# A change to a kernel

A Trainium2 kernel in raw Bass. Each change is traced through the code before it is run; then its result is given, and at the end why.

## The inputs

From the reference program:

~~~python
kernel_name = 'mk_vit_tower_cls_d1_tok_img1024_r4_43019d'
~~~

The reference program's inputs, by name, type and shape:

~~~text
x: float32 [64, 3, 224, 224]
cls_tok: float32 [1, 1, 256]
L0_tok_W: float32 [256, 768]
L0_tok_b: float32 [256]
L0_attn_w_qkv: float32 [768, 256]
L0_attn_w_out: float32 [256, 256]
L0_attn_b_out: float32 [256]
L0_ffn_W1: float32 [4, 256, 1024]
L0_ffn_b1: float32 [4, 1024]
L0_ffn_W2: float32 [4, 1024, 256]
L0_ffn_b2: float32 [4, 256]
L0_ffn_Wu: float32 [256, 1]
L0_ffn_bu: float32 [1]
~~~

## The kernel

This version passes the check below. Parts that the changes do not touch are left out, as marked.

~~~python
from contextlib import ExitStack
import concourse.bass as bass
from concourse import mybir
F32 = mybir.dt.float32
ACT = mybir.ActivationFunctionType
ALU = mybir.AluOpType
AX = mybir.AxisListType
P = 128
EPS = 1e-5
LN3 = 1.0986122886681098
def vit_block(nc, xT, cls_tok, w_tok, b_tok, pos, w_qk, w_v, w_o, b_o, w1, b1, w2, b2, wu, bu,
              ident_in, head_mask_in, class_mask_in, out):
    B, _, KT, SP_ = xT.shape
    D = w_tok.shape[2]
    DK = D // P
    H, HD = 16, D // 16
    S = SP_ - 1
    HB = SP_ // 2
    E, _, _, F = w1.shape
    FB = F // P
    PAIRS = B // 2
    N = 2 * S
    NPAD = N + 2
    GP = 200
    UNITS = E * FB
    rows_of = (HB, S - HB)
    LAST = PAIRS - 1
    with ExitStack() as ctx:
        def sb(name, shape):
            return ctx.enter_context(nc.sbuf_tensor(name, shape, F32))
        def sem(name):
            return ctx.enter_context(nc.semaphore(name))
# ... lines 33 to 38 stand in the diff
        wv = sb("wv", [P, DK, D])
        wo = sb("wo", [P, DK, D])
        w1s = sb("w1s", [P, E, DK, F])
        w2s = sb("w2s", [P, E, FB, D])
# ... lines 43 to 50 left out
        bub = sb("bub", [P, 1])
        x = sb("x", [P, 2, KT, SP_])
        h = sb("h", [P, 2, DK, N])
        hc = sb("hc", [P, DK, N])
# ... lines 55 to 64 stand in the diff
        att = sb("att", [P, DK, N])
        den = sb("den", [P, S])
        rden = sb("rden", [P, S])
        h2 = sb("h2", [P, 2, DK, NPAD])
        xn2 = sb("xn2", [P, 2, DK, N])
        carrier = sb("carrier", [P, 1])
        zb = sb("zb", [P, 2 * GP])
        ez = sb("ez", [P, 2 * GP])
        u = sb("u", [P, E - 1, 2 * GP])
        w_e = sb("w_e", [P, E * (2 * GP + 1)])
        hT = sb("hT", [P, 4, N])
        yw = sb("yw", [P, DK, N])
# ... lines 77 to 88 stand in the diff
        w_in = sem("w_in")
        ffn_in = sem("ffn_in")
        x_in = sem("x_in")
        rows_out = [sem(f"rows_out{i}") for i in range(2)]
        pool_const = sem("pool_const")
        prep = sem("prep")
# ... lines 95 to 106 left out
        ht_ready = sem("ht_ready")
        rstd_ready = sem("rstd_ready")
        xn_ready = sem("xn_ready")
        q_done = sem("q_done")
# ... lines 111 to 118 stand in the diff
        low_ready = sem("low_ready")
        lowT_done = sem("lowT_done")
        q_max_ready = sem("q_max_ready")
        gap_done = sem("gap_done")
# ... lines 123 to 159 left out
        rows_ready = sem("rows_ready")
        def at(pair, per, k):
            return pair * per + k
        def token_rows(pair, img, b):
            first = pair * 2 * S + img * S + b * HB
# ... lines 165 to 167 left out
        def bank(piece, pair):
            return ps[:, home(piece, pair), :]
        def wait(eng, s, value):
            if value > 0:
                eng.wait_ge(s, value)
# ... lines 173 to 177 left out
        def padded(flat):
            return flat.rearrange("p (a s) -> p a s", a=2)[:, :, 0:S]
# ... lines 180 to 186 left out
        def weighed(b, a):
            return ps[:, Y1 if b == 0 else U0 + weigh_turn(a) % 2, :]
        def block_of(pair, k):
            return k // 4, k // 2 % 2, k % 2
        def low_block(f, k):
            first = home("low_odd" if k % 2 else "low_even", f)
            return ps[:, first:first + 4, :]
# ... lines 194 to 200 stand in the diff
            def load_x(f):
                wait(sp, emb_done, at(f - 1, 2, 2))
                sp.dma_start(x[:], xT[2 * f:2 * f + 2].rearrange("a p k s -> p a k s")).then_inc(x_in, 16)
            def store(t):
                for img in range(2):
                    sp.wait_ge(rows_ready, at(t, 2, img + 1))
                    for b in range(2):
                        sp.dma_start(out[token_rows(t, img, b), :], rows[0:rows_of[b], img, b, :]).then_inc(rows_out[img], 16)
            for kk in range(KT):
                sp.dma_start(wtok[:, kk, :], w_tok[:, kk, :]).then_inc(first_in[kk], 16)
                sp.dma_start(x[:, :, kk, :], xT[0:2, :, kk, :].rearrange("a p s -> p a s")).then_inc(first_in[kk], 16)
            for dst, src in ((wqk, w_qk), (wv, w_v), (wo, w_o)):
# ... lines 213 to 217 left out
            def step(pair, has_b, has_f, has_n, has_t):
                if has_t:
# ... lines 220 to 223 left out
            for img in range(2):
                sp.wait_ge(rows_out[img], 32 * PAIRS)
        @block.gpsimd
        def _(pool):
# ... lines 228 to 234 stand in the diff
                pool.wait_ge(h_ready, at(f, 2, 2))
                wait(pool, v_done, at(f - 1, 2, 2))
                nc.gpsimd.tensor_tensor(xn[:, 0, 0:N], h[:, f % 2, 0, :], h[:, f % 2, 1, :], ALU.add).then_inc(hs_ready, 1)
            def sum_squares(f):
                pool.wait_ge(sq_ready, at(f, 1, 1))
                nc.gpsimd.tensor_tensor(xn[:, 0, 0:N], xn[:, 0, 0:N], xn[:, 1, 0:N], ALU.add).then_inc(sqs_ready, 1)
            def sum_h2(b):
                pool.wait_ge(h2_ready, at(b, 2, 2))
                wait(pool, up_done, at(b - 1, UNITS, 0))
                nc.gpsimd.tensor_tensor(xn2[:, b % 2, 0, :], h2[:, b % 2, 0, 0:N], h2[:, b % 2, 1, 0:N], ALU.add).then_inc(hs2_ready, 1)
            def sum_squares2(b):
                pool.wait_ge(sq2_ready, at(b, 1, 1))
                nc.gpsimd.tensor_tensor(xn2[:, b % 2, 0, :], xn2[:, b % 2, 0, :], xn2[:, b % 2, 1, :], ALU.add).then_inc(sqs2_ready, 1)
            def step(pair, has_b, has_f, has_n, has_t):
# ... lines 249 to 256 left out
        def _(act):
            nc.scalar.preload_act_table_set("natural_log_exp_and_others")
            act.dma_start(head_mask[:], head_mask_in).then_inc(const_in, 16)
# ... lines 260 to 270 left out
            act.wait_ge(prep, PREP)
            def square(b, k, half):
                act.wait_ge(gap_done, at(b, 8, k + 1))
                wait(act, av_done, at(b, 4, (k - 4) // 2 + 1))
                nc.scalar.activation(probs[:, k % 4, 4 * half:4 * half + 4, :].rearrange("p (r j) s -> p r (j s)", j=2),
                                     ps[0:HB, 2 * half:2 * half + 2, 0:N], ACT.Square, bias=1.5).then_inc(square_ready, 1)
            def log_of(b, k):
                act.wait_ge(poly_ready, at(b, 16, 2 * k + 2))
                nc.scalar.activation(probs[:, k % 4], probs[:, k % 4], ACT.Ln, bias=6.0).then_inc(ln_ready, 1)
            def invert(b, k):
                act.wait_ge(ln_ready, at(b, 8, k + 1))
                nc.scalar.activation(probs[:, k % 4], probs[:, k % 4], ACT.Exp, scale=-1.0).then_inc(probs_ready, 1)
            def halves(b, a):
                img, o = a // 2, a % 2
                act.wait_ge(av_done, at(b, 4, a + 1))
                wait(act, out_done, at(b - 1, 2, 2))
                nc.scalar.activation(att[:, o, img * S:(img + 1) * S], weighed(b, a)[:, 0:S], ACT.Copy, scale=head_mask[:, 0:1]).then_inc(half_ready, 1)
                wait(act, att_ready, at(b, 4, a))
                nc.scalar.activation(den[:], weighed(b, a)[:, 0:S], ACT.Copy, scale=head_mask[:, 1:2]).then_inc(half_ready, 1)
            def h_of(f, m):
                act.wait_ge(emb_done, at(f, 2, m + 1))
                wait(act, h2_ready, at(f - 2, 2, 2))
                nc.scalar.activation(two(h[:, f % 2, m, :])[:, :, 1:S], two(bank(f"embed{m}", f)[:, 0:2 * (S - 1)]), ACT.Identity,
                                     bias=bias_e[:, m:m + 1]).then_inc(h_ready, 1)
            def squares(f):
                act.wait_ge(hc_ready, at(f, 1, 1))
                nc.scalar.activation(xn[:, :, 0:N], hc[:], ACT.Square).then_inc(sq_ready, 1)
            def rs_of(f):
                act.wait_ge(vt_ready, at(f, 1, 1))
                wait(act, xn2_ready, at(f - 2, 1, 1))
                nc.scalar.activation(rstd[:], rt[:], ACT.Ln).then_inc(lnv_ready, 1)
                act.wait_ge(lnv_ready, at(f, 1, 1))
                nc.scalar.activation(rstd[:], rstd[:], ACT.Exp, scale=-0.5).then_inc(rs_ready, 1)
# ... lines 304 to 306 left out
            def rs2_of(b, has_f):
                act.wait_ge(vt2_ready, at(b, 1, 1))
                wait(act, xn_ready, at(b + 1, 1, 1) if has_f else at(b, 1, 1))
                nc.scalar.activation(rstd[:], rt[:], ACT.Ln).then_inc(lnv2_ready, 1)
                act.wait_ge(lnv2_ready, at(b, 1, 1))
                nc.scalar.activation(rstd[:], rstd[:], ACT.Exp, scale=-0.5).then_inc(rs2_ready, 1)
            def gate_product(b):
# ... lines 314 to 331 stand in the diff
                heads = v[:, img].rearrange("p t h c -> p (t h c)").rearrange("p (g x d) -> p g x d", x=4, d=HD)[:, :, 0:4:3, :]
                nc.scalar.activation(heads, bank(f"v{img}", f)[0:HB].rearrange("p (g c d) -> p g c d", c=2, d=HD), ACT.Copy).then_inc(v_ready, 1)
            def ez_of(n):
                act.wait_ge(zb_ready, at(n, 1, 1))
                wait(act, gate, at(n - 1, 4, 4))
                nc.scalar.activation(ez[:], zb[:], ACT.Exp, scale=-1.0).then_inc(ez_ready, 1)
            def rows_of_pair(t, img):
                act.wait_ge(rows_done, at(t, 2, img + 1))
                wait(act, rows_out[img], at(t, 32, 0))
                nc.scalar.activation(rows[:, img].rearrange("p b d -> p (b d)"), ps[0:HB, 1, :], ACT.Copy).then_inc(rows_ready, 1)
            def step(pair, has_b, has_f, has_n, has_t):
                b, f, n, t = pair, pair + 1, pair - 1, pair - 2
                unit = [0]
                def relus(count):
                    if not has_n:
                        return
                    for j in range(unit[0], unit[0] + count):
                        act.wait_ge(up_done, at(n, UNITS, j + 1))
                        wait(act, down_done, at(n, UNITS, j - 3))
                        nc.scalar.activation(hT[:, j % 4, :], ps[:, U0 + up_turn(j) % 2, 0:N], ACT.Relu,
                                             bias=b1s[:, j // FB, j % FB:j % FB + 1]).then_inc(relu_ready, 1)
                    unit[0] += count
                relus(1)
                for k in range(8):
# ... lines 356 to 364 left out
                        log_of(b, k)
                    if k in (0, 1) and has_f:
                        h_of(f, k)
# ... lines 368 to 398 stand in the diff
                        rs2_of(b, has_f)
                    if k == 6 and has_b:
                        gate_product(b)
            run_steps(step)
        @block.vector
        def _(dve):
            dve.wait_ge(const_in, 16 * CONSTS)
            dve.wait_ge(pool_const, POOL_CONSTS)
            nc.vector.tensor_tensor(bias_e[:], bias_e[:], pos_c[:], ALU.add).then_inc(prep, 1)
            for p in range(2):
                for m in range(DK):
                    ins = nc.vector.tensor_copy(two(h[:, p, m, :])[:, :, 0], cls_c[:, m:m + 1].broadcast_to((P, 2)))
# ... lines 411 to 416 stand in the diff
                part = probs[:, k % 4, 4 * half:4 * half + 4, :].rearrange("p (r j) s -> p r (j s)", j=2)
                nc.vector.scalar_tensor_tensor(out=part, in0=part, scalar=3.75, in1=ps[0:HB, 2 * half:2 * half + 2, 0:N],
                                               op0=ALU.add, op1=ALU.mult).then_inc(poly_ready, 1)
            def whole(b, a):
                img, o = a // 2, a % 2
                part = att[:, o, img * S:(img + 1) * S]
                dve.wait_ge(half_ready, at(b, 8, 2 * a + 2))
                nc.vector.scalar_tensor_tensor(out=part, in0=weighed(b, a)[:, S:N], scalar=head_mask[:, 1:2], in1=part,
                                               op0=ALU.mult, op1=ALU.add).then_inc(whole_ready, 1)
                nc.vector.scalar_tensor_tensor(out=den[:], in0=weighed(b, a)[:, S:N], scalar=head_mask[:, 0:1], in1=den[:],
                                               op0=ALU.mult, op1=ALU.add).then_inc(whole_ready, 1)
            def normal(b, a):
                img, o = a // 2, a % 2
                part = att[:, o, img * S:(img + 1) * S]
                dve.wait_ge(whole_ready, at(b, 8, 2 * a + 2))
                nc.vector.memset(carrier[:], 0.0)
                nc.vector.stream_shuffle(rden[:], den[:], [(i + HD) % 32 for i in range(32)]).then_inc(swap_ready, 1)
# ... lines 434 to 436 left out
                nc.vector.tensor_tensor(part, part, rden[:], ALU.mult).then_inc(att_ready, 1)
            def centre(f):
                dve.wait_ge(mean_done, at(f, 1, 1))
                wait(dve, z_done, at(f - 2, 1, 1))
                nc.vector.tensor_tensor(hc[:], h[:, f % 2], bank("mean", f)[:, 0:N].unsqueeze(1).broadcast_to((P, DK, N)),
                                        ALU.subtract).then_inc(hc_ready, 1)
            def centre2(b):
                dve.wait_ge(mean2_done, at(b, 1, 1))
                nc.vector.tensor_tensor(hc[:], h2[:, b % 2, :, 0:N], bank("mean2", b)[:, 0:N].unsqueeze(1).broadcast_to((P, DK, N)),
                                        ALU.subtract).then_inc(hc2_ready, 1)
            def spread(pair, piece, s_var, s_vt):
                dve.wait_ge(s_var, at(pair, 1, 1))
                nc.vector.tensor_scalar(rt[:], bank(piece, pair)[:, 0:N], EPS, None, ALU.add).then_inc(s_vt, 1)
            def refine(pair, s_rs, s_nt, s_ht, s_rstd):
                dve.wait_ge(s_rs, at(pair, 1, 1))
                nc.vector.tensor_tensor(rt[:], rt[:], rstd[:], ALU.mult).then_inc(s_nt, 1)
                dve.wait_ge(s_nt, at(pair, 1, 1))
                nc.vector.scalar_tensor_tensor(out=rt[:], in0=rt[:], scalar=-0.5, in1=rstd[:], op0=ALU.mult, op1=ALU.mult).then_inc(s_ht, 1)
                dve.wait_ge(s_ht, at(pair, 1, 1))
                nc.vector.scalar_tensor_tensor(out=rstd[:], in0=rt[:], scalar=1.5, in1=rstd[:], op0=ALU.add, op1=ALU.mult).then_inc(s_rstd, 1)
                dve.wait_ge(s_rstd, at(pair, 1, 1))
            def normal_rows(f):
                refine(f, rs_ready, nt_ready, ht_ready, rstd_ready)
                nc.vector.tensor_tensor(xn[:, :, 0:N], hc[:], rstd[:].unsqueeze(1).broadcast_to((P, DK, N)), ALU.mult).then_inc(xn_ready, 1)
# ... lines 461 to 482 stand in the diff
                                                   op0=ALU.mult, op1=ALU.add).then_inc(q_max_ready, 1)
            def h2_of(b, m):
                dve.wait_ge(late_in, 16 * LATE)
                dve.wait_ge(out_done, at(b, 2, m + 1))
                wait(dve, rows_done, at(b - 2, 2, 2))
                nc.vector.scalar_tensor_tensor(out=h2[:, b % 2, m, 0:N], in0=bank(f"out{m}", b)[:, 0:N], scalar=bo_c[:, m:m + 1], in1=h[:, b % 2, m, :],
                                               op0=ALU.add, op1=ALU.add).then_inc(h2_ready, 1)
            def gate_sum(b):
                dve.wait_ge(zp_ready, at(b, 1, 1))
                nc.vector.scalar_tensor_tensor(out=hc[:, 0, :], in0=xn2[:, b % 2, 1, :], scalar=wu_c[:, 1:2], in1=hc[:, 0, :],
                                               op0=ALU.mult, op1=ALU.add).then_inc(zs_ready, 1)
            def zb_of(b):
                dve.wait_ge(z_done, at(b, 1, 1))
                nc.vector.tensor_scalar(padded(zb[:]), two(bank("z", b)[:, 0:N]), bub[:], None, ALU.add).then_inc(zb_ready, 1)
            def gates(n):
                dve.wait_ge(ez_ready, at(n, 1, 1))
                nc.vector.tensor_scalar(ez[:], ez[:], 1.0, None, ALU.add).then_inc(gate, 1)
# ... lines 500 to 507 left out
                for i in range(1, E):
                    ins = nc.vector.tensor_scalar(u[:, i - 1, :], ez[:], 1.0 / (i + 1), None, ALU.mult)
                ins.then_inc(gate, 1)
                dve.wait_ge(gate, at(n, 4, 3))
                for i, above in ((1, -LN3), (2, 0.0), (3, LN3)):
                    for first, place, count in ((i * 2 * GP, 0, E - i), (E - i, E - i, i)):
                        ins = nc.vector.scalar_tensor_tensor(out=weights(first, count), in0=places(zb[:], place, count), scalar=above,
                                                             in1=places(u[:, i - 1, :], place, count), op0=ALU.is_gt, op1=ALU.mult)
                ins.then_inc(gate, 1)
            def y_weighted(n, e):
# ... lines 518 to 520 left out
                wait(dve, y_ready, at(n, 2 * E, 2 * e))
                for m in range(DK):
                    nc.vector.scalar_tensor_tensor(out=two(yw[:, m, :]), in0=two(ps[:, Y0 + m, 0:N]), scalar=b2s[:, e, m:m + 1], in1=weight_of(e),
                                                   op0=ALU.add, op1=ALU.mult).then_inc(yw_ready, 1)
            def y_added(n, e):
                for m in range(DK):
                    dve.wait_ge(yw_ready, at(n, 2 * E, 2 * e + m + 1))
                    part = h2[:, n % 2, m, 0:N]
                    nc.vector.tensor_tensor(part, part, yw[:, m, :], ALU.add).then_inc(y_ready, 1)
            def step(pair, has_b, has_f, has_n, has_t):
# ... lines 531 to 534 left out
                for k in range(8):
# ... lines 536 to 543 left out
                    if k == 4 and has_f:
                        spread(f, "var", var_done, vt_ready)
                    if k == 6 and has_n:
                        y_added(n, 0)
                    if k == 1 and has_n:
                        gates(n)
                    if k == 2 and has_f:
# ... lines 551 to 558 stand in the diff
                    if k in (0, 4) and has_n:
# ... lines 560 to 565 stand in the diff
                        y_added(n, k // 4 + 1)
                    if k == 1 and has_b:
                        normal(b, 3)
                    if k == 3 and has_b:
# ... lines 570 to 575 left out
                    if k == 5 and has_b:
                        spread(b, "var2", var2_done, vt2_ready)
# ... lines 578 to 586 left out
        def _(pe):
            mm = nc.tensor.matmul
            def transpose(dst, src, rows):
                return mm(dst, src, ident[0:rows, 0:rows], is_transpose=True, start=True, stop=True)
            def up(n, j):
# ... lines 592 to 596 left out
                if up_turn(j) - 2 in (weigh_turn(0), weigh_turn(1), weigh_turn(2), weigh_turn(3)):
                    a = [weigh_turn(a) for a in range(4)].index(up_turn(j) - 2)
                    wait(pe, relu_ready, at(n, UNITS, j))
                    wait(pe, whole_ready, at(min(n + 1, LAST), 8, 2 * a + 2))
                elif up_turn(j) - up_turn(j - 1) == 2:
                    wait(pe, relu_ready, at(n, UNITS, j))
                else:
                    wait(pe, relu_ready, at(n, UNITS, j - 1))
                for kk in range(DK):
                    ins = mm(ps[:, U0 + up_turn(j) % 2, 0:N], w1s[:, e, kk, f * P:(f + 1) * P], xn2[:, n % 2, kk, :], start=kk == 0, stop=kk == DK - 1)
                ins.then_inc(up_done, 1)
            def down(n, j):
# ... lines 609 to 612 left out
                if f == 0:
                    wait(pe, yw_ready, at(n, 2 * E, 2 * e))
                for m in range(DK):
                    ins = mm(ps[:, Y0 + m, 0:N], w2s[:, e, f, m * P:(m + 1) * P], hT[:, j % 4, :], start=f == 0, stop=f == FB - 1)
# ... lines 617 to 623 stand in the diff
                for j in range(2):
                    for r in range(4):
                        ins = mm(ps[0:HB, r, j * S:(j + 1) * S], k_one[32 * r:32 * r + 32, o, j, img * S + half * HB:img * S + (half + 1) * HB],
                                 q_max[32 * r:32 * r + 32, o, j, img * S:(img + 1) * S], start=True, stop=True)
# ... lines 628 to 640 stand in the diff
                if b > 0:
                    pe.wait_ge(relu_ready, at(b - 1, UNITS, UPS_BEFORE[a] - 1))
                wait(pe, whole_ready, at(b, 8, 2 * a))
                pe.wait_ge(probs_ready, at(b, 8, 2 * a + 2))
                pe.wait_ge(v_ready, at(b, 2, img + 1))
                for w in free:
                    pe.wait_ge(*w)
                for c in range(2):
                    for half in range(2):
                        for r in range(4):
                            ins = mm(weighed(b, a)[32 * r:32 * r + 32, c * S:(c + 1) * S], v[0:rows_of[half], img, half, 8 * o + 2 * r + c, :],
                                     probs[0:rows_of[half], (2 * a + half) % 4, 2 * r + 1 - c, :], start=half == 0, stop=half == 1)
                ins.then_inc(av_done, 1)
            def embed_first():
                for kk in range(KT):
                    pe.wait_ge(first_in[kk], 32)
                    for m in range(DK):
                        ins = mm(bank(f"embed{m}", 0)[:, 0:2 * (S - 1)], wtok[:, kk, m * P:(m + 1) * P], x[:, :, kk, 1:S], start=kk == 0, stop=kk == KT - 1)
                        if kk == KT - 1:
                            ins.then_inc(emb_done, 1)
            def embed(f, m, *free):
# ... lines 662 to 664 left out
                for kk in range(KT):
                    ins = mm(bank(f"embed{m}", f)[:, 0:2 * (S - 1)], wtok[:, kk, m * P:(m + 1) * P], x[:, :, kk, 1:S], start=kk == 0, stop=kk == KT - 1)
                ins.then_inc(emb_done, 1)
            def mean(f, *free):
# ... lines 669 to 671 left out
                mm(bank("mean", f)[:, 0:N], mean_w[:], xn[:, 0, 0:N], start=True, stop=True).then_inc(mean_done, 1)
            def variance(f, *free):
                pe.wait_ge(sqs_ready, at(f, 1, 1))
                for w in free:
                    pe.wait_ge(*w)
                mm(bank("var", f)[:, 0:N], mean_w[:], xn[:, 0, 0:N], start=True, stop=True).then_inc(var_done, 1)
            def mean2(b, *free):
                pe.wait_ge(hs2_ready, at(b, 1, 1))
                for w in free:
                    pe.wait_ge(*w)
                mm(bank("mean2", b)[:, 0:N], mean_w[:], xn2[:, b % 2, 0, :], start=True, stop=True).then_inc(mean2_done, 1)
            def variance2(b, *free):
                pe.wait_ge(sqs2_ready, at(b, 1, 1))
                for w in free:
                    pe.wait_ge(*w)
                mm(bank("var2", b)[:, 0:N], mean_w[:], xn2[:, b % 2, 0, :], start=True, stop=True).then_inc(var2_done, 1)
            def gate_logit(b, *free):
                pe.wait_ge(zs_ready, at(b, 1, 1))
# ... lines 690 to 703 stand in the diff
                for half in range(2):
                    first = img * S + half * HB
                    for kk in range(DK):
                        ins = mm(bank(f"v{img}", f)[0:HB, half * D:(half + 1) * D], xn[:, kk, first:first + HB], wv[:, kk, :], start=kk == 0, stop=kk == DK - 1)
                ins.then_inc(v_done, 1)
            def project_out(b, m, *free):
                pe.wait_ge(att_ready, at(b, 4, 4))
                for w in free:
                    pe.wait_ge(*w)
                for kk in range(DK):
                    ins = mm(bank(f"out{m}", b)[:, 0:N], wo[:, kk, m * P:(m + 1) * P], att[:, kk, :], start=kk == 0, stop=kk == DK - 1)
                ins.then_inc(out_done, 1)
            def lows_to_columns(f, img, *free):
                for w in free:
                    pe.wait_ge(*w)
                for o in range(2):
                    for half in range(2):
                        first = o * S + half * HB
                        ins = transpose(bank(f"low_t{img}", f)[:, first:first + rows_of[half]], lows[0:rows_of[half], img, half, o, :], rows_of[half])
                ins.then_inc(lowT_done, 1)
            def to_rows(t, img, *free):
                pe.wait_ge(y_ready, at(t, 2 * E, 2 * E))
                wait(pe, rows_ready, at(t, 2, img))
                for w in free:
                    pe.wait_ge(*w)
                for half in range(2):
                    first = img * S + half * HB
                    for m in range(DK):
                        ins = transpose(ps[0:HB, 1, half * D + m * P:half * D + (m + 1) * P], h2[:, t % 2, m, first:first + HB], P)
                ins.then_inc(rows_done, 1)
            def first_step():
                embed_first()
# ... lines 736 to 749 stand in the diff
                pe.wait_ge(const_in, 16 * CONSTS)
                lows_to_columns(0, 0, (low_ready, 4))
                lowest(0, 5, (q_max_ready, 2))
                lowest(0, 6, (low_ready, 5))
                lowest(0, 7, (low_ready, 6))
                lows_to_columns(0, 1, (low_ready, 8))
            def second_step():
                def read(halves):
                    return (poly_ready, halves)
                gap(0, 0, (low_ready, 8))
                embed(1, 0, (low_ready, 7))
                gap(0, 1, read(2))
                embed(1, 1)
                gap(0, 2, read(4))
                mean(1, (q_max_ready, 4))
                gap(0, 3, read(6))
                weigh(0, 0, (low_ready, 7))
                variance(1)
# ... lines 768 to 792 stand in the diff
                gate_logit(0)
                lowest(1, 7, (low_ready, at(1, 8, 7)))
                lows_to_columns(1, 1, (low_ready, at(1, 8, 8)), (q_max_ready, at(1, 4, 2)))
            def step(pair, has_b, has_f, has_n, has_t):
# ... lines 797 to 802 left out
                def experts(count):
                    if not has_n:
                        return
                    for i in range(place[0], place[0] + count):
                        if i == 0 or (i % 2 and i < 2 * UNITS - 1):
                            up(n, (i + 1) // 2)
                        else:
                            down(n, i // 2 - (i % 2 == 0))
                    place[0] += count
                def read(halves):
                    return (poly_ready, at(b, 16, halves))
# ... lines 814 to 831 left out
                if has_t:
                    to_rows(t, 0, *([read(5)] if has_b else []))
                experts(2)
                if has_b:
                    gap(b, 3, read(6), *([(hc_ready, at(f, 1, 1))] if has_f else []), *([(rows_ready, at(t, 2, 1))] if has_t else []))
                    weigh(b, 0)
                experts(2)
                experts(1)
                if has_b:
                    gap(b, 4, read(8))
                experts(2)
                if has_f:
                    variance(f, read(9))
                experts(2)
                if has_b:
                    gap(b, 5, read(10), *([(vt_ready, at(f, 1, 1))] if has_f else []))
# ... lines 848 to 891 stand in the diff
                    project_out(b, 1, (low_ready, at(f, 8, 4)) if has_f else read(16))
                experts(2)
                if has_f:
                    lowest(f, 4, (low_ready, at(f, 8, 4)), (h2_ready, at(b, 2, 2)))
                experts(2)
                if has_b:
                    mean2(b, (low_ready, at(f, 8, 5)) if has_f else (h2_ready, at(b, 2, 2)))
                if has_f:
                    lows_to_columns(f, 0, (low_ready, at(f, 8, 5)))
                experts(2)
                if has_f:
                    lowest(f, 5, (low_ready, at(f, 8, 5)), (q_max_ready, at(f, 4, 2)), (hc2_ready, at(b, 1, 1)))
                experts(2)
                if has_b:
                    variance2(b, (low_ready, at(f, 8, 6)) if has_f else (hc2_ready, at(b, 1, 1)))
# ... lines 907 to 919 left out
def kernel(x, cls_tok, L0_tok_W, L0_tok_b, L0_attn_w_qkv, L0_attn_w_out, L0_attn_b_out, L0_ffn_W1, L0_ffn_b1,
# ... lines 921 to 938 left out
    half = d // 2
    freq = np.power(10000.0, 2.0 * np.arange(half) / half).astype(np.float32).astype(np.float64)
    pos = np.stack([np.sin(freq), np.cos(freq)], axis=1).reshape(-1).astype(np.float32)
    rows = np.arange(128)
    head_mask = np.stack([(rows // 16) % 2 == 0, (rows // 16) % 2 == 1], axis=1).astype(np.float32)
# ... lines 944 to 974 left out
~~~

## The check

Each version is built for the chip and then run in the instruction-level simulator with its race detector on. The run must end, and the outputs must be finite and agree with the reference within bounds. A version can fail by a data race, a semaphore race, a deadlock, NaN or inf, wrong values, a read of memory that it has not written, or a refusal by the build. The simulator fills memory that was never written with NaN and refuses most reads of bytes that still belong to an earlier tile.

## Change 1, to the kernel above

~~~diff
--- before.py
+++ after.py
@@ -33,6 +33,7 @@
         ident = sb("ident", [P, P])
         head_mask = sb("head_mask", [P, 2])
         spare = sb("spare", [P, 2])
+        q_scale = sb("q_scale", [P, 2])
         mean_w = sb("mean_w", [P, P])
         wtok = sb("wtok", [P, KT, D])
         wqk = sb("wqk", [P, DK, 2 * D])
@@ -55,10 +56,8 @@
         xn = sb("xn", [P, DK, NPAD])
         rstd = sb("rstd", [P, N])
         rt = sb("rt", [P, N])
-        q = sb("q", [P, DK, NPAD])
-        k_own = sb("k_own", [P, DK, 2, N])
         k_one = sb("k_one", [P, DK, 2, NPAD])
-        q_max = sb("q_max", [P, DK, 2, N])
+        q_max = sb("q_max", [P, DK, 2, NPAD])
         v = sb("v", [HB, 2, 2, H, 32])
         lows = sb("lows", [HB, 2, 2, DK, P])
         probs = sb("probs", [HB, 4, 8, S])
@@ -77,12 +76,12 @@
         rows = sb("rows", [HB, 2, 2, D])
         ps = ctx.enter_context(nc.psum_tensor("ps", [P, 8, 512], F32))
         U0, U1, Y0, Y1 = 4, 5, 6, 7
-        HOMES = (dict(embed0=U0, embed1=U1, mean=Y0, var=Y1, q0=U0, k0=Y0, q1=U1, k1=Y1, v0=0, v1=1, low_even=U0, low_odd=0, low_t0=1,
-                      low_t1=Y0, out0=U1, out1=Y1, mean2=U0, var2=U1, z=U0),
-                 dict(embed0=U0, embed1=U1, mean=Y0, var=U0, q0=U1, k0=Y0, q1=U0, k1=U1, v0=U0, v1=Y0, low_even=0, low_odd=0, low_t0=Y0,
-                      low_t1=Y0,  out0=0, out1=1, mean2=0, var2=0, z=0),
-                 dict(embed0=0, embed1=0, mean=0, var=1, q0=1, k0=1, q1=0, k1=1, v0=0, v1=0, low_even=0, low_odd=0, low_t0=1, low_t1=1,
-                       out0=0, out1=1, mean2=0, var2=0, z=0))
+        HOMES = (dict(embed0=U0, embed1=U1, mean=Y0, var=Y1, q00=U0, k00=Y0, q10=U1, k10=Y1, q01=0, k01=1, q11=2, k11=3, v0=0, v1=1,
+                      low_even=U0, low_odd=0, low_t0=1, low_t1=Y0, out0=U1, out1=Y1, mean2=U0, var2=U1, z=U0),
+                 dict(embed0=U0, embed1=U1, mean=Y0, var=U0, q00=U1, k00=Y0, q10=U0, k10=U1, q01=Y0, k01=U0, q11=Y0, k11=U0, v0=U1, v1=U1,
+                      low_even=0, low_odd=0, low_t0=Y0, low_t1=Y0, out0=0, out1=1, mean2=0, var2=0, z=0),
+                 dict(embed0=0, embed1=0, mean=0, var=1, q00=0, k00=1, q10=0, k10=1, q01=0, k01=1, q11=0, k11=1, v0=0, v1=0,
+                      low_even=0, low_odd=0, low_t0=1, low_t1=1, out0=0, out1=1, mean2=0, var2=0, z=0))
         const_in = sem("const_in")
         late_in = sem("late_in")
         first_in = [sem(f"first_in{kk}") for kk in range(KT)]
@@ -111,8 +110,6 @@
         q_ready = sem("q_ready")
         k_done = sem("k_done")
         k_ready = sem("k_ready")
-        one_ready = sem("one_ready")
-        base_ready = sem("base_ready")
         v_done = sem("v_done")
         v_ready = sem("v_ready")
         low_done = sem("low_done")
@@ -194,7 +191,7 @@
         CONSTS = 5
         LATE = 4 + E
         POOL_CONSTS = 9
-        PREP = 3
+        PREP = 4
         block = ctx.enter_context(nc.Block())
         @block.sync
         def _(sp):
@@ -228,7 +225,7 @@
             nc.gpsimd.memset(mean_w[:], 1.0 / D).then_inc(pool_const, 1)
             for tile in (ones, v):
                 nc.gpsimd.memset(tile[:], 1.0).then_inc(pool_const, 1)
-            for tile in (xn, q, k_one, lows, h2, zb):
+            for tile in (xn, q_max, k_one, lows, h2, zb):
                 nc.gpsimd.memset(tile[:], 0.0).then_inc(pool_const, 1)
             pool.wait_ge(pool_const, POOL_CONSTS)
             def sum_h(f):
@@ -314,18 +311,12 @@
                 act.wait_ge(xn2_ready, at(b, 1, 1))
                 act.wait_ge(late_in, 16 * LATE)
                 nc.scalar.activation(hc[:, 0, :], xn2[:, b % 2, 0, :], ACT.Copy, scale=wu_c[:, 0:1]).then_inc(zp_ready, 1)
-            def q_of(f, o):
-                act.wait_ge(q_done, at(f, 2, o + 1))
-                wait(act, low_done, at(f - 1, 8, 8))
-                nc.scalar.activation(q[:, o, 0:N], bank(f"q{o}", f)[:, 0:N], ACT.Copy, scale=-float(HD) ** -0.5).then_inc(q_ready, 1)
-            def base_of(f, j):
-                wait(act, gap_done, at(f - 1, 8, 8))
-                act.wait_ge(q_ready, at(f, 2, 2))
-                nc.scalar.activation(q_max[:, :, j, :], q[:, :, 0:N], ACT.Copy, scale=head_mask[:, 1 - j:2 - j]).then_inc(base_ready, 1)
-            def one_of(f, j):
-                wait(act, gap_done, at(f - 1, 8, 8))
-                act.wait_ge(k_ready, at(f, 2, 2))
-                nc.scalar.activation(k_one[:, :, j, 0:N], k_own[:, :, j, :], ACT.Identity, bias=spare[:, j:j + 1]).then_inc(one_ready, 1)
+            def q_of(f, o, img):
+                act.wait_ge(q_done, at(f, 4, 2 * img + o + 1))
+                wait(act, gap_done, at(f - 1, 8, 4 * img + 4))
+                for j in range(2):
+                    ins = nc.scalar.activation(q_max[:, o, j, img * S:(img + 1) * S], bank(f"q{o}{img}", f)[:, 0:S], ACT.Copy, scale=q_scale[:, 1 - j:2 - j])
+                ins.then_inc(q_ready, 1)
             def v_of(f, img):
                 act.wait_ge(v_done, at(f, 2, img + 1))
                 wait(act, av_done, at(f - 1, 4, 2 * img + 2))
@@ -368,31 +359,28 @@
                     if k == 2 and has_t:
                         rows_of_pair(t, 0)
                     if k in (5, 6) and has_f:
-                        q_of(f, k - 5)
+                        q_of(f, k - 5, 0)
                     relus(1)
                     if k == 2 and has_f:
                         squares(f)
                     if k == 4 and has_f:
                         rs_of(f)
+                    if k == 7 and has_f:
+                        v_of(f, 0)
                     if has_b:
                         invert(b, k)
                 for k in range(8):
                     if k == 1 and has_b:
                         halves(b, 3)
                     relus(1)
-                    if k == 0 and has_f:
-                        base_of(f, 0)
-                        v_of(f, 0)
-                    if k == 1 and has_f:
-                        base_of(f, 1)
-                    if k == 1 and has_t:
-                        rows_of_pair(t, 1)
+                    if k in (0, 1) and has_f:
+                        q_of(f, k, 1)
                     if k == 2 and has_f:
                         v_of(f, 1)
+                    if k == 2 and has_t:
+                        rows_of_pair(t, 1)
                     if k < 7:
                         relus(1)
-                    if k in (2, 3) and has_f:
-                        one_of(f, k - 2)
                     if k == 4 and has_b:
                         squares2(b)
                     if k == 5 and has_b:
@@ -411,6 +399,7 @@
             ins.then_inc(prep, 1)
             nc.vector.tensor_reduce(out=spare[:], in_=ident[:].rearrange("p (r j x) -> p j r x", j=2, x=HD)[:, :, :, 0], op=ALU.add,
                                     axis=AX.X, negate=True).then_inc(prep, 1)
+            nc.vector.tensor_scalar(q_scale[:], head_mask[:], -float(HD) ** -0.5, None, ALU.mult).then_inc(prep, 1)
             dve.wait_ge(prep, PREP)
             def poly(b, k, half):
                 dve.wait_ge(square_ready, at(b, 16, 2 * k + half + 1))
@@ -461,22 +450,23 @@
             def normal_rows2(b):
                 refine(b, rs2_ready, nt2_ready, ht2_ready, rstd2_ready)
                 nc.vector.tensor_tensor(xn2[:, b % 2], hc[:], rstd[:].unsqueeze(1).broadcast_to((P, DK, N)), ALU.mult).then_inc(xn2_ready, 1)
-            def k_of(f, o):
-                dve.wait_ge(k_done, at(f, 2, o + 1))
-                wait(dve, low_done, at(f - 1, 8, 8))
-                wait(dve, one_ready, at(f - 1, 2, 2))
+            def k_of(f, o, img):
+                dve.wait_ge(k_done, at(f, 4, 2 * img + o + 1))
+                wait(dve, gap_done, at(f - 1, 8, 4 * img + 4))
                 for j in range(2):
-                    ins = nc.vector.tensor_scalar(k_own[:, o, j, :], bank(f"k{o}", f)[:, 0:N], head_mask[:, 1 - j:2 - j], None, ALU.mult)
+                    ins = nc.vector.tensor_scalar(k_one[:, o, j, img * S:(img + 1) * S], bank(f"k{o}{img}", f)[:, 0:S], head_mask[:, 1 - j:2 - j],
+                                                  spare[:, j:j + 1], ALU.mult, ALU.add)
                 ins.then_inc(k_ready, 1)
             def low(f, k):
                 img, o, half = block_of(f, k)
+                rows = rows_of[half]
                 dve.wait_ge(low_done, at(f, 8, k + 1))
                 wait(dve, lowT_done, at(f - 1, 2, img + 1))
-                nc.vector.tensor_reduce(out=lows[:, img, half, o, :].rearrange("p (h x) -> p h x", x=HD)[:, :, 0].rearrange("p (r j) -> p r j", j=2),
-                                        in_=low_block(f, k)[0:HB, :, 0:N].rearrange("p r (j s) -> p r j s", j=2), op=ALU.min, axis=AX.X).then_inc(low_ready, 1)
+                nc.vector.tensor_reduce(out=lows[0:rows, img, half, o, :].rearrange("p (h x) -> p h x", x=HD)[:, :, 0].rearrange("p (r j) -> p r j", j=2),
+                                        in_=low_block(f, k)[0:rows, :, 0:N].rearrange("p r (j s) -> p r j s", j=2), op=ALU.min, axis=AX.X).then_inc(low_ready, 1)
             def q_max_of(f, img):
                 dve.wait_ge(lowT_done, at(f, 2, img + 1))
-                dve.wait_ge(base_ready, at(f, 2, 2))
+                dve.wait_ge(q_ready, at(f, 4, 2 * img + 2))
                 for j in range(2):
                     part = q_max[:, :, j, img * S:(img + 1) * S]
                     nc.vector.scalar_tensor_tensor(out=part, in0=two(bank(f"low_t{img}", f)[:, 0:N]), scalar=head_mask[:, j:j + 1], in1=part,
@@ -551,8 +541,8 @@
                         centre(f)
                     if k == 4 and has_f:
                         normal_rows(f)
-                    if k in (6, 7) and has_f:
-                        k_of(f, k - 6)
+                    if k in (5, 6) and has_f:
+                        k_of(f, k - 5, 0)
                     if k in (3, 5, 7) and has_b:
                         normal(b, (k - 3) // 2)
                 for k in range(8):
@@ -560,6 +550,8 @@
                         y_weighted(n, k // 4 + 1)
                     if has_f:
                         low(f, k)
+                    if k in (0, 1) and has_f:
+                        k_of(f, k, 1)
                     if k == 1 and has_b:
                         whole(b, 3)
                     if k in (0, 4) and has_n:
@@ -617,7 +609,7 @@
                 ins.then_inc(down_done, 1)
             def gap(b, k, *free):
                 img, o, half = block_of(b, k)
-                pe.wait_ge(one_ready, at(b, 2, 2))
+                pe.wait_ge(k_ready, at(b, 4, 2 * img + 2))
                 pe.wait_ge(q_max_ready, at(b, 4, 2 * img + 2))
                 for w in free:
                     pe.wait_ge(*w)
@@ -628,13 +620,16 @@
                 ins.then_inc(gap_done, 1)
             def lowest(f, k, *free):
                 img, o, half = block_of(f, k)
-                pe.wait_ge(q_ready, at(f, 2, 2))
-                pe.wait_ge(k_ready, at(f, 2, 2))
-                for w in free:
-                    pe.wait_ge(*w)
-                for r in range(4):
-                    ins = mm(low_block(f, k)[0:HB, r, 0:N], q[32 * r:32 * r + 32, o, img * S + half * HB:img * S + (half + 1) * HB],
-                             k_own[32 * r:32 * r + 32, o, :, img * S:(img + 1) * S], start=True, stop=True)
+                rows = rows_of[half]
+                pe.wait_ge(q_ready, at(f, 4, 2 * img + 2))
+                pe.wait_ge(k_ready, at(f, 4, 2 * img + 2))
+                for w in free:
+                    pe.wait_ge(*w)
+                first = img * S + half * HB
+                for j in range(2):
+                    for r in range(4):
+                        ins = mm(low_block(f, k)[0:rows, r, j * S:(j + 1) * S], q_max[32 * r:32 * r + 32, o, j, first:first + rows],
+                                 k_one[32 * r:32 * r + 32, o, j, img * S:(img + 1) * S], start=True, stop=True)
                 ins.then_inc(low_done, 1)
             def weigh(b, a, *free):
                 img, o = a // 2, a % 2
@@ -690,14 +685,15 @@
                 for w in free:
                     pe.wait_ge(*w)
                 mm(bank("z", b)[:, 0:N], ones[:], hc[:, 0, :], start=True, stop=True).then_inc(z_done, 1)
-            def project(f, piece, column, s_done, *free):
+            def project(f, name, o, img, *free):
                 pe.wait_ge(xn_ready, at(f, 1, 1))
                 pe.wait_ge(w_in, 16 * 3)
                 for w in free:
                     pe.wait_ge(*w)
+                column = (name == "k") * D + o * P
                 for kk in range(DK):
-                    ins = mm(bank(piece, f)[:, 0:N], wqk[:, kk, column:column + P], xn[:, kk, 0:N], start=kk == 0, stop=kk == DK - 1)
-                ins.then_inc(s_done, 1)
+                    ins = mm(bank(f"{name}{o}{img}", f)[:, 0:S], wqk[:, kk, column:column + P], xn[:, kk, img * S:(img + 1) * S], start=kk == 0, stop=kk == DK - 1)
+                ins.then_inc(q_done if name == "q" else k_done, 1)
             def project_v(f, img, *free):
                 for w in free:
                     pe.wait_ge(*w)
@@ -736,14 +732,14 @@
                 pe.wait_ge(pool_const, POOL_CONSTS)
                 mean(0)
                 variance(0)
-                project(0, "q0", 0, q_done)
-                project(0, "k0", D, k_done)
-                project(0, "q1", P, q_done)
-                project(0, "k1", D + P, k_done)
-                project_v(0, 0)
-                project_v(0, 1)
+                for img in range(2):
+                    for o in range(2):
+                        project(0, "q", o, img)
+                        project(0, "k", o, img)
                 lowest(0, 0)
-                lowest(0, 1, (v_ready, 2))
+                project_v(0, 0, (q_ready, 3))
+                project_v(0, 1, (k_ready, 3))
+                lowest(0, 1, (v_ready, 2), (q_ready, 4), (k_ready, 4))
                 lowest(0, 2, (low_ready, 1))
                 lowest(0, 3, (low_ready, 2))
                 lowest(0, 4, (low_ready, 3))
@@ -768,25 +764,29 @@
                 gap(0, 4, read(8))
                 gap(0, 5, read(10))
                 weigh(0, 1, (whole_ready, 2))
-                project(1, "q0", 0, q_done)
-                project(1, "k0", D, k_done)
+                project(1, "q", 0, 0)
+                project(1, "k", 0, 0)
+                project(1, "q", 1, 0)
                 gap(0, 6, read(12))
-                project(1, "q1", P, q_done)
-                project(1, "k1", D + P, k_done, (q_ready, at(1, 2, 1)))
+                project(1, "k", 1, 0, (q_ready, at(1, 4, 1)))
                 gap(0, 7, read(14))
                 weigh(0, 2, (whole_ready, 4))
-                project_v(1, 0, (q_ready, at(1, 2, 2)))
+                project(1, "q", 0, 1, (k_ready, at(1, 4, 1)))
+                project(1, "k", 0, 1, (q_ready, at(1, 4, 2)))
+                project_v(1, 0, (k_ready, at(1, 4, 2)))
                 lowest(1, 0, read(16))
+                project(1, "q", 1, 1, (q_ready, at(1, 4, 3)))
+                project(1, "k", 1, 1, (k_ready, at(1, 4, 3)))
                 lowest(1, 1, (low_ready, at(1, 8, 1)))
                 weigh(0, 3, (whole_ready, 6))
-                project_v(1, 1, (k_ready, at(1, 2, 1)))
+                project_v(1, 1, (v_ready, at(1, 2, 1)))
                 lowest(1, 2, (low_ready, at(1, 8, 2)))
-                project_out(0, 0, (k_ready, at(1, 2, 2)))
+                lowest(1, 3, (low_ready, at(1, 8, 3)))
+                project_out(0, 0, (v_ready, at(1, 2, 2)))
                 project_out(0, 1, (whole_ready, 8))
-                lowest(1, 3, (low_ready, at(1, 8, 3)))
-                mean2(0, (v_ready, at(1, 2, 1)))
+                mean2(0, (k_ready, at(1, 4, 4)))
                 lowest(1, 4, (low_ready, at(1, 8, 4)))
-                lows_to_columns(1, 0, (v_ready, at(1, 2, 2)))
+                lows_to_columns(1, 0, (q_ready, at(1, 4, 4)))
                 variance2(0)
                 lowest(1, 5, (low_ready, at(1, 8, 5)))
                 lowest(1, 6, (low_ready, at(1, 8, 6)))
@@ -848,44 +848,49 @@
                     weigh(b, 1)
                 experts(2)
                 if has_f:
-                    project(f, "q0", 0, q_done, read(11))
-                experts(2)
-                if has_b:
-                    gap(b, 6, read(12), *([(q_ready, at(f, 2, 1))] if has_f else []))
-                experts(2)
-                if has_f:
-                    project(f, "q1", P, q_done, read(13))
-                    project(f, "k0", D, k_done, read(13))
-                experts(2)
-                if has_b:
-                    gap(b, 7, read(14), *([(q_ready, at(f, 2, 2)), (k_ready, at(f, 2, 1))] if has_f else []))
+                    project(f, "q", 0, 0, read(11))
+                    project(f, "k", 0, 0, read(11))
+                experts(2)
+                if has_b:
+                    gap(b, 6, read(12), *([(q_ready, at(f, 4, 1)), (k_ready, at(f, 4, 1))] if has_f else []))
+                experts(2)
+                if has_f:
+                    project(f, "q", 1, 0, read(13))
+                    project(f, "k", 1, 0, read(13))
+                experts(2)
+                if has_b:
+                    gap(b, 7, read(14), *([(q_ready, at(f, 4, 2)), (k_ready, at(f, 4, 2))] if has_f else []))
                     weigh(b, 2)
                 experts(2)
                 if has_f:
-                    project(f, "k1", D + P, k_done, read(15))
-                experts(2)
-                if has_f:
-                    lowest(f, 0, *([read(16)] if has_b else [(q_ready, at(f, 2, 2))]), (k_ready, at(f, 2, 2)))
-                experts(2)
-                if has_f:
-                    project_v(f, 0, (low_ready, at(f, 8, 1)))
-                experts(2)
-                if has_f:
-                    lowest(f, 1, (low_ready, at(f, 8, 1)), (v_ready, at(f, 2, 1)))
+                    project_v(f, 0, read(15))
+                experts(2)
+                if has_f:
+                    lowest(f, 0, read(16), (v_ready, at(f, 2, 1)))
+                experts(2)
+                if has_f:
+                    project(f, "q", 0, 1, (low_ready, at(f, 8, 1)))
+                    project(f, "k", 0, 1, (low_ready, at(f, 8, 1)))
+                experts(2)
+                if has_f:
+                    lowest(f, 1, (low_ready, at(f, 8, 1)), (q_ready, at(f, 4, 3)), (k_ready, at(f, 4, 3)))
                 if has_b:
                     weigh(b, 3)
                 experts(2)
+                if has_f:
+                    project(f, "q", 1, 1, (low_ready, at(f, 8, 2)))
+                    project(f, "k", 1, 1, (low_ready, at(f, 8, 2)))
+                experts(2)
+                if has_f:
+                    lowest(f, 2, (low_ready, at(f, 8, 2)), (q_ready, at(f, 4, 4)), (k_ready, at(f, 4, 4)))
+                experts(2)
+                if has_f:
+                    project_v(f, 1, (low_ready, at(f, 8, 3)))
                 if has_t:
-                    to_rows(t, 1, *([(low_ready, at(f, 8, 2))] if has_f else [read(16)] if has_b else []))
-                experts(2)
-                if has_f:
-                    lowest(f, 2, (low_ready, at(f, 8, 2)), *([(rows_ready, at(t, 2, 2))] if has_t else []))
-                experts(2)
-                if has_f:
-                    project_v(f, 1, (low_ready, at(f, 8, 3)))
-                experts(2)
-                if has_f:
-                    lowest(f, 3, (low_ready, at(f, 8, 3)), (v_ready, at(f, 2, 2)))
+                    to_rows(t, 1, *([(low_ready, at(f, 8, 3))] if has_f else [read(16)] if has_b else []))
+                experts(2)
+                if has_f:
+                    lowest(f, 3, (low_ready, at(f, 8, 3)), (v_ready, at(f, 2, 2)), *([(rows_ready, at(t, 2, 2))] if has_t else []))
                 experts(2)
                 if has_b:
                     project_out(b, 0, (low_ready, at(f, 8, 4)) if has_f else read(16))
~~~

### Trace

1. Hunks in order.
- Buffers: `q_scale` is new, `q` and `k_own` go, and `q_max` widens to NPAD.
- HOMES: eight projection pieces `q/k{o}{img}` replace four, and v0/v1 move for pair 1.
- Semaphores: `one_ready` and `base_ready` go, PREP becomes 4, and the pool memset list swaps `q` for `q_max`.
- Scalar: `q_of(f,o,img)` writes `q_max` directly, `base_of` and `one_of` go, and `v_of(f,0)` moves to first-loop k=7.
- Vector: `q_scale` prep, `k_of(f,o,img)` into `k_one`, `low` on `rows` partitions, and a new wait in `q_max_of`.
- Tensor: `gap`, `lowest` and `project` are altered, and so are first_step, second_step and the steady step.

2. Constants. The prep increments printed are bias_e, the cls copy, spare and q_scale, so four against PREP = 4. The pool memsets are 1 + 2 + 6 = 9, which equals POOL_CONSTS. `q_scale` is written after const_in, and the other engines see it after `prep`. SBUF use shrinks, since two buffers leave and only a few bytes are added.

3. Algebra. Does the -1 in `k_one` spoil `lowest`? `spare[:, j]` is -1 at partition 32r+16j. `q_scale[:, 1-j]` zeroes q there, so the product adds 0. The maximum lands there only in `q_max_of(f, img)`, which waits `lowT_done`. That transpose follows all four `low_ready` of the image. The sum is therefore unchanged, and the scale HD^-0.5 multiplies a 0/1 mask.

4. Operands. `k_of` has one PSUM tensor input and two fp32 [P,1] scalars. The Trainium skill's Vector scalar operand rule asks only that both share a dtype, and they do. In `lowest`, half 1 reads columns S+HB up to 2S, inside NPAD.

5. Reuse across pairs. `q_of` and `k_of` wait `gap_done at(f-1, 8, 4*img+4)`. For image 0 that covers gaps 0..3, the readers of those columns. For image 1 it covers gap 7. Earlier `lowest` reads of the same columns lie before those gaps on the tensor queue. This closes.

6. Steady-step banks (HOMES[2]). q00 in bank 0 and k00 in bank 1 follow read(11), when half 0 of gap 5 is read. `gap(b,6)` waits for both q_ready and k_ready. q01 and k01 follow low_ready 1, and `lowest(f,1)` waits for count 3 of each. v1 and `to_rows` use banks 0 and 1, and `lowest(f,3)` waits for both readers. The number of `experts(2)` calls in the hunk stays 13. Opening calls are left out, so exact relu margins cannot be counted here.

7. First step, tensor queue, f = 0 (HOMES[0]). The order is q00→4, k00→6, q10→5, k10→7, q01→0, k01→1, q11→2, k11→3. These have no free waits. q_done and k_done reach 4. Next is `lowest(0, 0)`, which waits q_ready ≥ 2 and k_ready ≥ 2 and writes banks 4..7. Then come:
 `project_v(0, 0, (q_ready, 3))`
 `project_v(0, 1, (k_ready, 3))`.
The free waits run first: `for w in free: pe.wait_ge(*w)`. The first project_v matmul is thus held until q_ready is 3, because v0 shares bank 0 with q01.

8. Who raises q_ready to 3? Only `q_of`, on the Scalar engine, increments it, once per call after two activations. The Scalar step for pair = -1 has f = 0 and only has_f true. The calls in first-loop order are:
 k=5: `q_of(f, k - 5, 0)` = q_of(0,0,0), q_done ≥ 1, q_ready → 1.
 k=6: q_of(0,1,0), q_done ≥ 2, q_ready → 2.
 k=7: `if k == 7 and has_f: v_of(f, 0)`.
 Only then, second loop k=0: `q_of(f, k, 1)` = q_of(0,0,1), which would make q_ready 3.
The wait `gap_done at(-1, ...)` is non-positive at every one of these, so `wait` skips it.

9. What does `v_of(0, 0)` wait for? `act.wait_ge(v_done, at(f, 2, img + 1))` gives v_done ≥ 1. v_done is incremented only by `project_v`, at the end of its loop, and the first such call is the one held in step 7.

10. The cycle, with values. The tensor queue stands at q_ready ≥ 3 with q_ready = 2. The Scalar queue stands at v_done ≥ 1 with v_done = 0. Each value can be raised only by an instruction behind the other's wait. Both waits sit in their engines' in-order streams, so neither later instruction is reached. Could another route supply them? `project_v` appears in first_step only after that wait, and the Vector engine touches neither semaphore. `q_of` is called only from the printed Scalar step, which `run_steps(step)` drives. No route remains.

11. Is this also present in second_step? There `project_v(1, 0, (k_ready, at(1, 4, 2)))` needs only the image-0 k copies, made by the Vector engine in its first loop, so v_done arrives before the Scalar engine needs it. The q11 projection waits for q_ready 3 of pair 1 after that project_v, which agrees with the Scalar order. In the steady step `project_v(f, 0, read(15))` also precedes q01. The cycle is specific to the first step.

12. Vector queue in the first step. k_of(0,0,0) and k_of(0,1,0) complete, and `low(0,0)` follows `lowest(0,0)`. k_of for image 1 needs k_done 3 and 4, already given. `low(0,1)` needs `lowest(0,1)`, which is behind the blocked project_v, so this engine stops too, after one image-1 k copy.

13. Weighing. Steps 2 to 6 and 11 show no data race or illegal operand in the printed places. The circular wait of steps 7 to 10 arises on every schedule, during the first pair, before any output row is stored. The forecast is that the run stops with the tensor and Scalar engines waiting on each other.

Verdict before the run: it deadlocks (chance of passing: 3 in 100).

### Result

The version deadlocked.

~~~text
DeadlockException: Deadlock detected!
simulate(): machine quiescent with 55 timeline(s) still parked — deadlock:
  core 0 I-15300: parked on SemWait { wait: SyncWait { sync_type: semaphore, id: 131, ant_name: Some("q_ready"), wait_mode: sem_ge_imm, wait_value: Some(3), wait_reg: None }, receive_overhead_ns: 29 }
  core 0 I-348: parked on SemWait { wait: SyncWait { sync_type: semaphore, id: 116, ant_name: Some("h_ready"), wait_mode: sem_ge_imm, wait_value: Some(4), wait_reg: None }, receive_overhead_ns: 8 }
  core 0 I-696: parked on SemWait { wait: SyncWait { sync_type: semaphore, id: 134, ant_name: Some("v_done"), wait_mode: sem_ge_imm, wait_value: Some(1), wait_reg: None }, receive_overhead_ns: 8 }
[cut]
~~~

## Trying a fix

Steps 7-10 found it: I-15300 waits for q_ready 3, I-696 for v_done 1; the cut list leaves the rest unseen. Another cycle hides behind: lowest(0, 1) waits for k_ready 4, while the Vector engine runs low(0, 1) before k_of(0, 1, 1). Both need new banks and order.

~~~diff
--- before.py
+++ after.py
@@ -77,5 +77,5 @@
         ps = ctx.enter_context(nc.psum_tensor("ps", [P, 8, 512], F32))
         U0, U1, Y0, Y1 = 4, 5, 6, 7
-        HOMES = (dict(embed0=U0, embed1=U1, mean=Y0, var=Y1, q00=U0, k00=Y0, q10=U1, k10=Y1, q01=0, k01=1, q11=2, k11=3, v0=0, v1=1,
+        HOMES = (dict(embed0=U0, embed1=U1, mean=Y0, var=Y1, q00=U0, k00=Y0, q10=U1, k10=Y1, q01=0, k01=1, q11=U0, k11=U1, v0=2, v1=3,
                       low_even=U0, low_odd=0, low_t0=1, low_t1=Y0, out0=U1, out1=Y1, mean2=U0, var2=U1, z=U0),
                  dict(embed0=U0, embed1=U1, mean=Y0, var=U0, q00=U1, k00=Y0, q10=U0, k10=U1, q01=Y0, k01=U0, q11=Y0, k11=U0, v0=U1, v1=U1,
@@ -733,13 +733,14 @@
                 mean(0)
                 variance(0)
-                for img in range(2):
-                    for o in range(2):
-                        project(0, "q", o, img)
-                        project(0, "k", o, img)
+                for o, img in ((0, 0), (1, 0), (0, 1)):
+                    project(0, "q", o, img)
+                    project(0, "k", o, img)
                 lowest(0, 0)
-                project_v(0, 0, (q_ready, 3))
-                project_v(0, 1, (k_ready, 3))
-                lowest(0, 1, (v_ready, 2), (q_ready, 4), (k_ready, 4))
-                lowest(0, 2, (low_ready, 1))
+                project_v(0, 0)
+                project_v(0, 1)
+                project(0, "q", 1, 1, (low_ready, 1))
+                project(0, "k", 1, 1, (low_ready, 1))
+                lowest(0, 1, (v_ready, 2), (q_ready, 3), (k_ready, 3))
+                lowest(0, 2, (low_ready, 1), (q_ready, 4), (k_ready, 4))
                 lowest(0, 3, (low_ready, 2))
                 lowest(0, 4, (low_ready, 3))
~~~

Banks 2 and 3 are unused when project_v writes them, so v_done needs no later q_of. The q11 and k11 pieces enter banks 4 and 5 after low(0, 0), and lowest(0, 2) waits for their readers; lowest(0, 1) now needs only k_ready 3. Counts keep their order. The remaining risk is a later fault that the early stop hid, chiefly the steady step's relu order in left-out lines. A pass is likelier than not. Chance of passing: 77 in 100.

The patched version passed the check.

The patched version passes, though not run on a chip. The patch cures the fault: `project_v` no longer waits for a later copy. No run tested the second cycle alone. "Both need new banks and order" is too strong: by the printed order, calling `q_of(0, 0, 1)` ahead of `v_of(0, 0)` and `k_of(0, 1, 1)` ahead of `low(0, 1)` would also end both cycles with the banks as they were. Given up: q11 and k11 ahead of `lowest(0, 0)`. The `(low_ready, 1)` kept on `lowest(0, 2)` is redundant.

## Why change 1 failed

The rule comes from the code: neither of two waits can end when the increment that each needs stands behind the other in an in-order queue. The second cycle obeys it too.

Before the change, `project_v(0, 0)` had no free wait and every first-step `lowest` needed q_ready and k_ready only at 2.

A chip would hang too: the Trainium skill's "Debugging Trainium Hangs" names unsatisfiable semaphore waits as a cause, and TensorE's reorder window moves only LDWEIGHTS.

The trace in hindsight. The forecast was right. Steps 7 to 10 decided it.

Step 10 is false in "the Vector engine touches neither semaphore": `q_max_of` has `dve.wait_ge(q_ready, at(f, 4, 2 * img + 2))`. Vector only never raises q_ready, so the conclusion stands.

Step 12 is true as far as it goes, but it blames only the blocked `project_v`. It overlooks that `lowest(0, 1)` itself waits for a copy that Vector makes after `low(0,1)`.

Step 8 leans on the left-out `run_steps` for the pair = -1 step. Step 6 leaves the relu margins open. The patched version, which leaves the steady step as it was, met no objection to them in the simulator.

To carry over. When a change adds or raises a semaphore wait, for a shared PSUM bank or for any other reason, list every engine's calls in order for each kind of step, the special-cased ones included. Check that the increment it needs does not stand behind a wait that only the held instruction, or one behind it in its queue, can satisfy. After finding one cycle, test the waits behind it as well.
